# A change to a kernel

A Trainium2 kernel in raw Bass. Each change is traced through the code before it is run; then its result is given, and at the end why.

## The inputs

From the reference program:

~~~python
kernel_name = 'mk_metaformer_d2_conv_nhwc512_r4_e36d92'
~~~

The reference program's inputs, by name, type and shape:

~~~text
x: float32 [8, 32, 64, 128]
L0_conv_w1r: float32 [32, 32, 32, 32]
L0_conv_w1i: float32 [32, 32, 32, 32]
L0_conv_w2r: float32 [32, 32, 32, 32]
L0_conv_w2i: float32 [32, 32, 32, 32]
L1_conv_lin_w: float32 [4, 128, 128]
L1_conv_lin_b: float32 [4, 128]
L1_conv_bn_g: float32 [4, 128]
L1_conv_bn_b: float32 [4, 128]
L1_conv_bn_m: float32 [4, 128]
L1_conv_bn_v: float32 [4, 128]
L1_ffn_Wg: float32 [128, 8]
L1_ffn_bg: float32 [8]
L1_ffn_W1: float32 [8, 128, 512]
L1_ffn_b1: float32 [8, 512]
L1_ffn_W2: float32 [8, 256, 128]
L1_ffn_b2: float32 [8, 128]
~~~

## The kernel

This version passes the check below. Parts that the changes do not touch are left out, as marked.

~~~python
from contextlib import ExitStack
import numpy as np
import concourse.bass as bass
from concourse import mybir
F32 = mybir.dt.float32
F32R = mybir.dt.float32r
BF16 = mybir.dt.bfloat16
I32 = mybir.dt.int32
U32 = mybir.dt.uint32
ALU = mybir.AluOpType
ACT = mybir.ActivationFunctionType
AXX = mybir.AxisListType.X
P = 128
B, H, W, C = 8, 32, 64, 128
HP = H // 2
G = 4
L, M = 64, 32
L2 = L // 2
O = 32
# ... lines 20 to 24 left out
E, DFF = 8, 256
PAIRS = E * (E - 1) // 2
SLOT_TILES = 156
SCALE, SHIFT, WA, WB, OFFA, OFFB, ROW = range(C, C + 7)
XW = C + 8
# ... lines 30 to 35 left out
def spectral_tables():
# ... lines 37 to 63 left out
    inv[:, M] = 0.0
    inv_bd = np.zeros((P, 2 * C), np.float32)
    inv_bd[:64, :C] = inv_bd[64:, C:] = inv.T
    return {
        "identity": np.eye(P, dtype=np.float32),
        "first_rank": np.tile(16.0 - np.arange(16), (P, NT)).astype(np.float32),
        "expert_number": np.tile(np.arange(E), (P, NT)).astype(np.float32),
        "pair_number": np.tile(np.arange(PAIRS), (P, 1)).astype(np.float32),
        "token_row": (np.arange(NTILES)[None, :] * P + np.arange(P)[:, None]).astype(np.int32),
        "token_before": np.triu(np.ones((P, P)), 1).astype(np.float32),
        "nibble_key": np.tile(np.arange(16) - 16.0, (P, NT)).astype(np.float32),
        "head_mask": np.tile(np.kron(np.eye(HEADS), np.full((C // HEADS,) * 2, ATTN_SCALE / 2)), (1, G)).astype(np.float32),
        "legendre_analysis": ana_bd.reshape(P, M * P),
        "legendre_synthesis": syn_bd.reshape(P, M * P),
        "fourier_forward": fwd.astype(np.float32),
        "fourier_inverse": inv_bd,
    }
def build(nc, t, out):
    with ExitStack() as ctx:
        def sb(name, shape, dt=F32, at=ctx):
            return at.enter_context(nc.sbuf_tensor(name, shape, dt))
        def pb(name, shape, dt=F32, at=ctx):
            return at.enter_context(nc.psum_tensor(name, shape, dt))
        def sem(name):
            return ctx.enter_context(nc.semaphore(name))
        x_sb = sb("x_sb", [P, B * HP, XW])
        ident = sb("ident", [P, P])
        minus_half = sb("minus_half", [P, 2 * HP])
        x_view = t["x"].rearrange("b (hp ip) w c -> b (ip w) hp c", ip=2)
        slots = nc.dram_tensor("slots", [SLOT_TILES * P, XW], F32, kind="Internal").ap()
        spectral_conv(nc, t, sb, pb, sem, x_sb, ident, minus_half, x_view)
        routing = Routing(sb, sem)
        with ExitStack() as a:
            weights = spiking_weights(nc, t, sb, pb, sem, ident, minus_half, a, routing)
            opcode_and_spikes(nc, t, sb, pb, sem, x_sb, ident, minus_half, weights, slots, routing)
        experts(nc, t, sb, pb, sem, x_sb, ident, slots, routing, out)
class Routing:
# ... lines 101 to 110 stand in the diff
        self.s_raw = sem("f_raw_weights")
        self.s_placed = sem("r_placed")
        self.s_sc = sem("rows_scattered")
    def scatter(self, nc, slots, x_sb, w, q):
        tile = (q // 2) * HP + w * 2 + q % 2
        at = self.pos[:, w * NT + q:w * NT + q + 1]
        nc.gpsimd.indirect_dma_start(slots, bass.IndirectOffsetOnAxis(at, 0), x_sb[:, tile, :], None).then_inc(self.s_sc, 16)
class Chain:
    def __init__(self, eng, s, base=0):
        self.eng, self.s, self.n, self.base = eng, s, 0, base
    def link(self, ins):
        self.n += 1
        ins.then_inc(self.s, 1)
        self.eng.wait_ge(self.s, self.base + self.n)
def moments(nc, chain, st, tmp, eps, sign=1.0):
    nc.vector.tensor_tensor(tmp[:, 0, :], st[:, :, 1], st[:, :, 4], ALU.add)
    nc.vector.tensor_tensor(tmp[:, 2, :], st[:, :, 2], st[:, :, 5], ALU.add)
    chain.link(nc.vector.tensor_tensor(tmp[:, 1, :], st[:, :, 1], st[:, :, 4], ALU.subtract))
    nc.vector.tensor_scalar(tmp[:, 0, :], tmp[:, 0, :], 0.5 * sign, None, ALU.mult)
    chain.link(nc.vector.scalar_tensor_tensor(tmp[:, 1, :], tmp[:, 1, :], 0.25, tmp[:, 1, :], ALU.mult, ALU.mult))
    chain.link(nc.vector.scalar_tensor_tensor(tmp[:, 2, :], tmp[:, 2, :], 1.0 / C, tmp[:, 1, :], ALU.mult, ALU.add))
    return nc.vector.tensor_scalar(tmp[:, 2, :], tmp[:, 2, :], eps, None, ALU.add)
def layer_norm_stats(nc, chain, st, tmp, src, n, eps, sign=1.0):
    for q in range(n):
        ins = nc.vector.bn_stats(st[:, q, :], src(q))
    chain.link(ins)
    return moments(nc, chain, st, tmp, eps, sign)
LN_LINKS = 4
def inverse_deviation(nc, tmp, minus_half):
    return nc.gpsimd.tensor_tensor(tmp[:, 3, :], tmp[:, 2, :], minus_half[:, 0:tmp.shape[2]], ALU.pow)
def spectral_conv(nc, t, sb, pb, sem, x_sb, ident, minus_half, x_view):
    spectral_w = [t["L0_conv_w1r"], t["L0_conv_w1i"], t["L0_conv_w2r"], t["L0_conv_w2i"]]
    coef = nc.dram_tensor("coefficients", [2, M // MQ, H, L, MQ * RB], F32, kind="Internal").ap()
    mixed = nc.dram_tensor("mixed", [2, NCH, P, M * 16], F32, kind="Internal").ap()
    with ExitStack() as both:
        wc = sb("wc", [P, 2, O, LQ, M], at=both)
        s_w = [sem("mix_weights_0"), sem("mix_weights_1")]
# ... lines 148 to 153 left out
        with ExitStack() as a:
# ... lines 155 to 184 left out
            with nc.Block() as block:
# ... lines 186 to 205 left out
                def _(dve):
# ... lines 207 to 211 left out
                    def normalise(pair, k):
# ... lines 213 to 215 left out
                        for q in range(HP):
                            ins = nc.vector.tensor_scalar(y[:, k, q, :], x_sb[:, bass.ds(b * HP + q, 1), 0:C],
                                                          tmp[:, k, 0, q:q + 1], tmp[:, k, 3, q:q + 1],
                                                          ALU.subtract, ALU.mult)
# ... lines 220 to 315 left out
        with ExitStack() as a:
# ... lines 317 to 340 left out
            with nc.Block() as block:
# ... lines 342 to 405 left out
                def _(pe):
                    pe.sem_inc(s_mm, 2)
                    with pe.Fori(0, NCH // 2) as pair:
                        for k in range(2):
# ... lines 410 to 415 left out
                            for l in range(LQ):
                                for m in range(M):
                                    half, col = m // (M // 2), (m % (M // 2)) * O
                                    ins = nc.tensor.matmul(ps_m[32 * l:32 * l + 32, k, half, col:col + O],
# ... lines 420 to 522 left out
                        for g in range(2):
                            n = (pair * 2 + k) * 2 + g
                            dve.wait_ge(s_y, n + 3)
                            for bank in range(2):
                                rows = x_sb[:, bass.ds(n * 2 * G + bank * G, G), 0:C]
                                ins = nc.vector.tensor_tensor(
                                    rows, rows, ps_y[:, g, bank * 2:bank * 2 + 2].rearrange("p q (j c) -> p (q j) c", j=2), ALU.add)
                            ins.then_inc(s_yfree, 1)
def split3(nc, chain, parts, x, rest):
    chain.link(nc.vector.tensor_copy(parts[0], x))
    chain.link(nc.vector.tensor_tensor(rest, x, parts[0], ALU.subtract))
    chain.link(nc.vector.tensor_copy(parts[1], rest))
    return nc.vector.tensor_tensor(parts[2], rest, parts[1], ALU.subtract)
def spiking_weights(nc, t, sb, pb, sem, ident, minus_half, keep, routing):
    wqkv = sb("wqkv", [P, 3 * C], at=keep)
    wo = sb("wo", [P, 3, C], BF16, at=keep)
    bias = sb("bias", [P, 4 * C], BF16, at=keep)
    ones = sb("ones", [P, P], BF16, at=keep)
    with ExitStack() as a:
        lw = sb("lw", [P, 4, C], at=a)
        par = sb("par", [P, 5, 4], at=a)
        col = sb("col", [P, 3, 4], at=a)
        bpart = sb("bpart", [P, 4, 3], at=a)
        bhalf = sb("bhalf", [P, 3, 4], BF16, at=a)
        rest = sb("rest", [P, C], at=a)
        rest4 = sb("rest4", [P, 4], at=a)
        ps_w = pb("ps_w", [P, 4 * C], at=a)
        ps_b = pb("ps_b", [3, 4 * C], at=a)
        s_load = sem("w_loaded")
        s_chain = sem("w_chain")
        s_var = sem("w_variance")
        s_rstd = sem("w_inverse_deviation")
        s_scaled = sem("w_scaled")
        s_t = sem("w_transposed")
        with nc.Block() as block:
            @block.sync
            def _(sp):
                sp.dma_start(lw[:, :, :], t["L1_conv_lin_w"].rearrange("i d c -> d i c")).then_inc(s_load, 16)
# ... lines 561 to 569 stand in the diff
                pool.wait_ge(s_var, 1)
                nc.gpsimd.tensor_tensor(col[:, 0, :], col[:, 0, :], minus_half[:, 0:4], ALU.pow).then_inc(s_rstd, 1)
            @block.vector
            def _(dve):
                chain = Chain(dve, s_chain)
                dve.wait_ge(s_load, 96)
                nc.vector.memset(bias[:, :], 0.0)
                nc.vector.memset(ones[:, :], 0.0)
                nc.vector.tensor_scalar(col[:, 0, :], par[:, 4, :], 1e-5, None, ALU.add).then_inc(s_var, 1)
                dve.wait_ge(s_rstd, 1)
                nc.vector.memset(ones[0:3, :], 1.0)
                nc.vector.tensor_tensor(col[:, 1, :], par[:, 1, :], col[:, 0, :], ALU.mult)
                chain.link(nc.vector.tensor_tensor(col[:, 2, :], par[:, 0, :], par[:, 3, :], ALU.subtract))
                chain.link(nc.vector.tensor_tensor(col[:, 2, :], col[:, 2, :], col[:, 1, :], ALU.mult))
                chain.link(nc.vector.tensor_tensor(col[:, 2, :], col[:, 2, :], par[:, 2, :], ALU.add))
                chain.link(nc.vector.tensor_scalar(col[:, 2, :], col[:, 2, :], 0.5, None, ALU.mult))
                for i in range(4):
                    ins = nc.vector.tensor_scalar(lw[:, i, :], lw[:, i, :], col[:, 1, i:i + 1], 0.5, ALU.mult, ALU.mult)
# ... lines 588 to 594 stand in the diff
                nc.vector.tensor_copy(bias[0:3, :], ps_b[:, :])
                split3(nc, chain, [wo[:, n, :] for n in range(3)], ps_w[:, 3 * C:4 * C], rest[:, :])
            @block.tensor
            def _(pe):
                pe.wait_ge(s_scaled, 1)
                for i in range(4):
                    nc.tensor.transpose(ps_w[:, i * C:(i + 1) * C], lw[:, i, :], ident[:, :])
                for i in range(4):
                    ins = nc.tensor.transpose(ps_b[:, i * C:(i + 1) * C], bpart[:, i, :], ident[:, :])
                ins.then_inc(s_t, 1)
    return wqkv, wo, bias, ones
def opcode_and_spikes(nc, t, sb, pb, sem, x_sb, ident, minus_half, weights, slots, routing):
    wqkv, wo, bias, ones = weights
    xv = x_sb[:, :, 0:C].rearrange("p (b i j) c -> p b i j c", b=B, j=2)
    def payload(k, v):
        return x_sb[:, :, k].rearrange("p (b i j) -> p b i j", b=B, j=2)[:, :, v, :]
    def by_batch(row):
        return row.rearrange("p (b j) -> p b j", j=2)
    with ExitStack() as a:
        rank = sb("rank", [P, NT, 16], at=a)
        key = sb("key", [P, NT, 16], at=a)
        mask = sb("mask", [P, G * C], at=a)
        st = sb("e_st", [P, NT, 6], at=a)
        st2 = sb("e_st2", [P, NT, 6], at=a)
        tmp = sb("e_tmp", [P, 2, 4, NT], at=a)
        u = sb("u", [P, NT, C], at=a)
        win = sb("win", [P, 3, NT, 16], at=a)
        first = sb("first", [P, 3, NT], at=a)
        fl = sb("fl", [P, 4, NT], at=a)
        ints = sb("ints", [P, 10, NT], I32, at=a)
        flt = sb("flt", [P, 4, NT], at=a)
        eq = sb("eq", [P, 2, NT, 16], at=a)
        z = sb("z", [P, NT, C], at=a)
        zT = sb("zT", [P, NT, P], at=a)
        v1 = sb("v1", [P, 2, 2, 3 * C], at=a)
        r1 = sb("r1", [P, 2, 3 * C], at=a)
        spk = sb("spk", [P, B, 2, 3 * C], BF16, at=a)
        kvm = sb("kvm", [P, 2, 2, G * C], BF16, at=a)
# ... lines 633 to 642 left out
        wg = sb("wg", [P, E], at=a)
        bg = sb("bg", [P, E], at=a)
        num = sb("num", [P, NT, E], at=a)
        pair_no = sb("pair_no", [P, PAIRS], at=a)
        before_f = sb("before_f", [P, P], at=a)
        before = sb("before", [P, P], BF16, at=a)
# ... lines 649 to 652 left out
        lg = sb("lg", [P, NT, E], at=a)
        first_pick = sb("first_pick", [P, NT, E], at=a)
        low = sb("low", [P, NT, E], at=a)
# ... lines 656 to 679 left out
        ps_log, ps_rank = ps_q[:, 0, 0, 0:NT * E], ps_q[:, 1, 0, 0:(NT + 1) * PAIRS]
# ... lines 681 to 691 left out
        s_placed = routing.s_placed
# ... lines 693 to 730 left out
        def rows_of(act, i, out, n):
            for q in range(NT):
                ins = nc.scalar.activation(out[:, q, :], tile(i)(q), ACT.Identity,
                                           bias=tmp[:, n, 1, q:q + 1], scale=tmp[:, n, 3, q:q + 1])
# ... lines 735 to 741 left out
        def ffn_flags(dve, i):
# ... lines 743 to 745 left out
            for n, lo in enumerate((16, 20, 24)):
                ins = nc.vector.scalar_tensor_tensor(win[:, n], u[:, :, lo:lo + 16], 0.5, rank[:, :, :], ALU.is_gt, ALU.mult)
# ... lines 748 to 756 left out
        def ffn_shift(dve, i):
            chain = Chain(dve, s_chain, i * PREP_LINKS + FLAG_LINKS)
            lo, hi, sa, val, shl, shr, res, rlo, rhi = (ints[:, n, :] for n in range(9))
            chain.link(nc.vector.scalar_tensor_tensor(val, hi, 4, lo, ALU.logical_shift_left, ALU.bitwise_or))
# ... lines 761 to 770 left out
            for n in range(2):
                ins = nc.vector.tensor_tensor(eq[:, n], key[:, :, :], flt[:, 2 + n, :].unsqueeze(2).broadcast_to([P, NT, 16]),
# ... lines 773 to 775 left out
        def ffn_add(dve, i):
            chain = Chain(dve, s_chain, i * PREP_LINKS + FFN_LINKS - ADD_LINKS)
            for n, lo in enumerate((32, 36)):
                part = u[:, :, lo:lo + 16]
# ... lines 780 to 793 left out
        def route_scale(dve, v):
            dve.wait_ge(s_rrstd, v + 1)
            nc.vector.tensor_copy(payload(SCALE, v), by_batch(r_tmp[:, 3, :]))
            nc.vector.scalar_tensor_tensor(payload(SHIFT, v), by_batch(r_tmp[:, 0, :]), -1.0, by_batch(r_tmp[:, 3, :]), ALU.mult, ALU.mult)\
                .then_inc(s_rn, 1)
        def route_choose(dve, v):
# ... lines 800 to 802 left out
            wide = lambda x: x.unsqueeze(2).broadcast_to([P, NT, E])
            chain.link(nc.vector.tensor_tensor(lg[:, :, :], ps_log.rearrange("p (q e) -> p q e", e=E),
                                               bg[:, :].unsqueeze(1).broadcast_to([P, NT, E]), ALU.add))
            def largest(n):
# ... lines 807 to 809 left out
                chain.link(nc.vector.scalar_tensor_tensor(low[:, :, :], low[:, :, :], float(E), num[:, :, :], ALU.mult, ALU.add))
# ... lines 811 to 817 left out
            chain.link(nc.vector.tensor_scalar(pair[:, 2, :], pair[:, 0, :], -0.5, E - 1.5, ALU.mult, ALU.add))
            chain.link(nc.vector.tensor_tensor(pair[:, 2, :], pair[:, 2, :], pair[:, 0, :], ALU.mult))
            chain.link(nc.vector.scalar_tensor_tensor(pair[:, 2, :], pair[:, 2, :], -1.0, pair[:, 1, :], ALU.add, ALU.add))
            nc.vector.tensor_tensor(chosen[:, 0:NT, :], pair_no[:, :].unsqueeze(1).broadcast_to([P, NT, PAIRS]),
                                    pair[:, 2, :].unsqueeze(2).broadcast_to([P, NT, PAIRS]), ALU.is_equal).then_inc(s_ch, 1)
            assert chain.n == CHOOSE_LINKS, chain.n
        def route_place(dve, v):
            chain = Chain(dve, s_rchain, v * R_LINKS + 1 + LN_LINKS + CHOOSE_LINKS)
            wide = lambda x: x.unsqueeze(1).broadcast_to([P, NT, PAIRS])
# ... lines 827 to 835 left out
            chain.link(nc.vector.tensor_tensor(start[:, :], upto[:, 1, 16:], fresh[:, :], ALU.subtract))
# ... lines 837 to 839 left out
            nc.vector.tensor_tensor(back[:, :], opened[:, :], start[:, :], ALU.subtract)
# ... lines 841 to 848 left out
            nc.vector.tensor_tensor(end[:, 1, :], end[:, 0, :], opened[:, :], ALU.subtract)
            chain.link(nc.vector.tensor_reduce(spot[:, :], place[:, 0], AXX, ALU.add))
            chain.link(nc.vector.scalar_tensor_tensor(end[:, 1, :], fresh[:, :], 0.0, end[:, 1, :], ALU.is_gt, ALU.mult))
            nc.vector.tensor_copy(routing.pos[:, bass.ds(v * NT, NT)], spot[:, :]).then_inc(s_placed, 1)
# ... lines 853 to 861 left out
        def route_logits(pe, v):
            pe.wait_ge(s_rz, v * 4 + 4)
            for q in range(NT):
                ins = nc.tensor.matmul(ps_log[:, q * E:(q + 1) * E], zT[:, q, :], wg[:, :], start=True, stop=True)
# ... lines 866 to 873 left out
        def route_rows(act, v):
            act.wait_ge(s_rn, v + 1)
            for q in range(NT):
                at = (q // 2) * HP + v * 2 + q % 2
                at = slice(at, at + 1) if isinstance(at, int) else bass.ds(at, 1)
                ins = nc.scalar.activation(r_y[:, q, :], xv[:, q // 2, v, q % 2, :], ACT.Identity,
                                           bias=x_sb[:, at, SHIFT], scale=x_sb[:, at, SCALE])
# ... lines 881 to 886 left out
        def neurons(dve, i, ahead=None, statistics_of=None, route=None):
# ... lines 888 to 915 left out
            def masked(bp):
                dve.wait_ge(s_kv, i * 4 + bp + 1 + 1)
                dve.wait_ge(s_o, i * B + max(2 * bp - 2, 0) + 1)
                for ip in range(2):
                    ins = nc.vector.tensor_tensor(kvm[:, bp % 2, ip], ps_kv[:, ip], mask[:, :], ALU.mult)
# ... lines 921 to 961 left out
        def project(pe, i):
            for b in range(B):
# ... lines 964 to 969 left out
                for j in range(2):
                    q = 2 * b + j
                    dst = ps_q[:, b % 2, j]
                    nc.tensor.matmul(dst[:, 0:P], wqkv[:, 0:C], zT[:, q, :], start=True, stop=False)
                    nc.tensor.matmul(dst[:, 0:P], bias[:, 0:C], ones[:, :], start=False, stop=True)
                    nc.tensor.matmul(dst[:, P:3 * P], zT[:, q, :], wqkv[:, C:3 * C], start=True, stop=False)
                    ins = nc.tensor.matmul(dst[:, P:3 * P], ones[:, :], bias[:, C:3 * C], start=False, stop=True)
                ins.then_inc(s_qkv, 1)
        def attend(pe, i, beside=None):
            def key_values(bp):
                pe.wait_ge(s_spk, i * B + 2 * bp + 2 + 1)
                pe.wait_ge(s_kvm, i * 4 + bp + 1)
                for n in range(4):
                    b, j = 2 * bp + n // 2, n % 2
# ... lines 984 to 998 left out
            def output(b):
                pe.wait_ge(s_so, i * B + b + 1 + 1)
                pe.wait_ge(s_vy, i * B + b + 1)
                for j in range(2):
# ... lines 1003 to 1005 left out
                    ins = nc.tensor.matmul(ps_y[:, j * C:(j + 1) * C], ones[:, :], bias[:, 3 * C:4 * C],
# ... lines 1007 to 1038 left out
        def scatter(pool, w, q):
# ... lines 1040 to 1044 left out
            routing.scatter(nc, slots, x_sb, w, q)
# ... lines 1046 to 1055 left out
        def gap_of(pool, v):
            pool.wait_ge(s_ch, v + 1)
            nc.gpsimd.tensor_tensor(gap[:, :], top[:, 1], top[:, 0], ALU.subtract).then_inc(s_gap, 1)
        SHARE_LINKS = 5
        def pay(pool, v):
# ... lines 1061 to 1063 left out
            chain.link(nc.gpsimd.tensor_tensor(rise[:, :], lead[:, 1, :], lead[:, 0, :], ALU.subtract))
            for n, op in enumerate((ALU.is_gt, ALU.is_lt, ALU.is_gt)):
                nc.gpsimd.tensor_scalar(order[:, n, :], rise[:, :], 0.0, None, op)
            pool.wait_ge(s_exp, v + 1)
            chain.link(nc.gpsimd.tensor_scalar(total[:, :], power[:, :], 1.0, None, ALU.add))
            chain.link(nc.gpsimd.tensor_tensor(share[:, 0, :], total[:, :], inverse[:, :], ALU.pow))
            chain.link(nc.gpsimd.tensor_tensor(share[:, 1, :], power[:, :], share[:, 0, :], ALU.mult))
            nc.gpsimd.tensor_tensor(shares[:, 0], share[:, :, :], order[:, 0:2, :], ALU.mult)
            chain.link(nc.gpsimd.tensor_tensor(shares[:, 1], share[:, :, :], order[:, 1:3, :], ALU.mult))
            nc.gpsimd.tensor_tensor(payload(WA, v), by_batch(shares[:, 0, 0, :]), by_batch(shares[:, 0, 1, :]), ALU.add)
            nc.gpsimd.tensor_tensor(payload(WB, v), by_batch(shares[:, 1, 0, :]), by_batch(shares[:, 1, 1, :]), ALU.add)\
                .then_inc(s_paid, 1)
            assert chain.n == SHARE_LINKS
        def scale_shift(pool, n, s, i):
            inverse_deviation(nc, tmp[:, n], minus_half).then_inc(s, 1)
            pool.wait_ge(s, i * 2 + 1)
            nc.gpsimd.tensor_tensor(tmp[:, n, 1, :], tmp[:, n, 0, :], tmp[:, n, 3, :], ALU.mult).then_inc(s, 1)
        def deviation(pool, i):
            pool.wait_ge(s_var, i + 1)
            scale_shift(pool, 0, s_rstd, i)
        def deviation_2(pool, i):
            pool.wait_ge(s_var2, i + 1)
            scale_shift(pool, 1, s_rstd2, i)
        with nc.Block() as block:
            @block.sync
            def _(sp):
                sp.dma_start(rank[:, :, :], t["first_rank"].rearrange("p (q k) -> p q k", k=16)).then_inc(s_const, 16)
                sp.dma_start(key[:, :, :], t["nibble_key"].rearrange("p (q k) -> p q k", k=16)).then_inc(s_const, 16)
                sp.dma_start(mask[:, :], t["head_mask"]).then_inc(s_const, 16)
                sp.dma_start(wg[:, :], t["L1_ffn_Wg"]).then_inc(s_const, 16)
                sp.dma_start(bg[:, :], t["L1_ffn_bg"].rearrange("(a e) -> a e", a=1).broadcast_to([P, E])).then_inc(s_const, 16)
                sp.dma_start(num[:, :, :], t["expert_number"].rearrange("p (q e) -> p q e", e=E)).then_inc(s_const, 16)
                sp.dma_start(pair_no[:, :], t["pair_number"]).then_inc(s_const, 16)
                sp.dma_start(before_f[:, :], t["token_before"]).then_inc(s_const, 16)
                sp.wait_ge(s_zero, 2)
                part = SLOT_TILES // 4
                for n in range(4):
                    sp.dma_start(slots.rearrange("(q p) c -> p q c", p=P)[:, n * part:(n + 1) * part, :],
# ... lines 1102 to 1113 stand in the diff
                sp.wait_ge(s_clear, 16 * 4)
            @block.vector
            def _(dve):
                for s in (s_z, s_v, s_kvm, s_vo, s_vy):
                    dve.sem_inc(s, 1)
                dve.sem_inc(s_rchain, 1)
                dve.sem_inc(s_ranked, 1)
                dve.sem_inc(s_paid, 1)
                nc.vector.memset(zero[:, :], 0.0).then_inc(s_zero, 1)
                dve.wait_ge(s_zero, 1)
                nc.vector.memset(zero[:, ROW:ROW + 1].bitcast(I32), TOKENS).then_inc(s_zero, 1)
                nc.vector.memset(every[:, :], 1.0)
                nc.vector.memset(chosen[:, :, :], 0.0)
                nc.vector.memset(fill[:, :], 0.0)
                nc.vector.memset(opened[:, :], 0.0)
                nc.vector.memset(base[:, :], 0.0)
                nc.vector.memset(upto[:, :, :], 0.0)
                statistics(dve, 0)
                dve.wait_ge(s_const, 128)
                nc.vector.tensor_copy(before[:, :], before_f[:, :]).then_inc(s_set, 1)
                dve.wait_ge(s_set, 1)
                ffn_flags(dve, 0)
                statistics(dve, 1)
                ffn_shift(dve, 0)
                ffn_add(dve, 0)
                z_statistics(dve, 0)
                neurons(dve, 0, ahead=1, statistics_of=2)
                with dve.Fori(1, NP2 - 2) as i:
                    neurons(dve, i, ahead=i + 1, statistics_of=i + 2, route=i - 1)
                neurons(dve, NP2 - 2, ahead=NP2 - 1, route=NP2 - 3)
                neurons(dve, NP2 - 1, route=NP2 - 2)
                v = NP2 - 1
                route_stats(dve, v)
                route_scale(dve, v)
                route_choose(dve, v)
                route_place(dve, v)
            @block.gpsimd
            def _(pool):
# ... lines 1152 to 1160 left out
                for i in range(NP2):
# ... lines 1162 to 1169 left out
                    if i:
                        pay(pool, i - 1)
# ... lines 1172 to 1176 left out
                pay(pool, v)
# ... lines 1178 to 1195 left out
                with act.Fori(1, NP2 - 2) as i:
                    major(i)
                    route_rows(act, i - 1)
                    route_major(act, i - 1)
                    z_rows(act, i + 1)
                    exponential(i - 1)
                    ffn_rows(act, i + 2)
                for i in range(NP2 - 2, NP2):
                    major(i)
                    route_rows(act, i - 1)
                    route_major(act, i - 1)
                    if i == NP2 - 2:
                        z_rows(act, i + 1)
                    exponential(i - 1)
                route_rows(act, NP2 - 1)
                route_major(act, NP2 - 1)
                exponential(NP2 - 1)
            @block.tensor
            def _(pe):
                for s in (s_tr, s_qkv, s_kv, s_o, s_y):
                    pe.sem_inc(s, 1)
                pe.wait_ge(s_set, 1)
                turn(pe, 0)
                project(pe, 0)
                attend(pe, 0)
                with pe.Fori(1, NP2) as i:
                    turn(pe, i)
                    project(pe, i)
                    attend(pe, i, beside=i - 1)
                for g in range(4):
                    route_turn(pe, NP2 - 1, NP2 - 1, g)
                route_logits(pe, NP2 - 1)
                route_rank(pe, NP2 - 1)
def experts(nc, t, sb, pb, sem, x_sb, ident, slots, routing, out):
    STEPS, SLOTS, RES = 3 * G, 3, 6
    TURNS = SLOT_TILES // STEPS
    out_rows = out.rearrange("b h w c -> (b h w) c")
# ... lines 1233 to 1238 stand in the diff
        pay = sb("pay", [P, SLOTS, G, XW], at=a)
        index = sb("index", [P, SLOTS, G], U32, at=a)
        u = sb("u_rows", [P, SLOTS, G * P], at=a)
        uTh = sb("uTh", [P, SLOTS, G * P], F32R, at=a)
        uTl = sb("uTl", [P, SLOTS, G * P], F32R, at=a)
        sil = sb("sil", [P, 2, 2, DFF], at=a)
        act_rows = sb("act_rows", [P, 2, 2, DFF], at=a)
        aT = sb("aT", [P, 2, 2 * DFF], at=a)
        part = sb("part", [P, 2, C], at=a)
        res = sb("res", [P, RES, C], at=a)
        ps_h = pb("ps_h", [P, 2, 2, 2 * DFF], at=a)
        ps_a = pb("ps_a", [P, 2 * DFF], at=a)
# ... lines 1251 to 1256 stand in the diff
        s_in = [sem(f"slot_rows_{k}") for k in range(SLOTS)]
        s_beat = sem("f_beat")
        s_prep = sem("slot_normalised")
        s_turn = sem("slot_transposed")
        s_uh = sem("slot_upper")
        s_ul = sem("slot_rest")
        s_h = sem("slot_hidden")
        s_sil = sem("slot_silu")
        s_act = sem("slot_gated")
        s_at = sem("slot_gated_transposed")
        s_ac = sem("slot_gated_copied")
        s_y = sem("slot_expert_out")
        s_part = sem("slot_first_added")
        s_o = sem("slot_result")
        s_out = [sem(f"result_scattered_{k}") for k in range(RES)]
        def need(eng, s, value):
            if not isinstance(value, int) or value > 0:
                eng.wait_ge(s, value)
        def one(at):
            return slice(at, at + 1) if isinstance(at, int) else bass.ds(at, 1)
        with nc.Block() as block:
            @block.sync
            def _(sp):
                def load(i, m):
# ... lines 1281 to 1286 stand in the diff
                for m in range(SLOTS):
                    load(0, m)
                with sp.Fori(1, TURNS) as i:
                    for m in range(SLOTS):
                        load(i, m)
                for k in range(RES):
                    sp.wait_ge(s_out[k], SLOT_TILES // RES * 16)
            @block.gpsimd
            def _(pool):
                def prepare(i, m):
                    g = i * SLOTS + m
                    pool.wait_ge(s_in[m], i * 16 + 16)
                    need(pool, s_turn, g - 2)
                    for q in range(G):
                        n = (m - SLOTS) * G + q
# ... lines 1302 to 1308 stand in the diff
                    n = i * STEPS + m
                    pool.wait_ge(s_o, n + 1)
                    pool.sem_inc(s_beat, 1)
                    at = index[:, (m // G) % SLOTS, m % G:m % G + 1]
                    nc.gpsimd.indirect_dma_start(out_rows, bass.IndirectOffsetOnAxis(at, 0), res[:, m % RES, :], None,
                                                 bounds_check=TOKENS - 1, oob_is_err=False).then_inc(s_out[m % RES], 16)
                def turn(i, head=False, last=False):
                    for m in range(STEPS):
                        if m % G == 0 and not (last and m == STEPS - G):
                            prepare(i + (m + G) // STEPS, (m // G + 1) % SLOTS)
                        if m >= 3 or not head:
                            scatter(i, m - 3)
                v = NP2 - 1
                pool.wait_ge(routing.s_placed, v + 1)
                for q in range(NT):
                    routing.scatter(nc, slots, x_sb, v, q)
                prepare(0, 0)
                turn(0, head=True)
                with pool.Fori(1, TURNS - 1) as i:
                    turn(i)
                turn(TURNS - 1, last=True)
                for m in range(3):
# ... lines 1331 to 1341 stand in the diff
                    dve.wait_ge(s_uh, g + 1)
                    nc.vector.tensor_tensor(uTl[:, m], ps_u[:, :], uTh[:, m].bitcast(F32), ALU.subtract).then_inc(s_ul, 1)
                def gated(n, k):
                    dve.wait_ge(s_sil, n + 1)
                    need(dve, s_at, n - 1)
                    nc.vector.tensor_tensor(act_rows[:, k], ps_h[:, k, :, DFF:], sil[:, k], ALU.mult).then_inc(s_act, 1)
                def first_part(i, m):
                    n, k, row = i * STEPS + m, m % 2, pay[:, (m // G) % SLOTS, m % G]
                    dve.wait_ge(s_y, n + 1)
                    nc.vector.scalar_tensor_tensor(part[:, k, :], ps_y[:, k, 0:C], row[:, WA:WA + 1], row[:, 0:C],
                                                   ALU.mult, ALU.add).then_inc(s_part, 1)
                def result(i, m):
                    n, k, row = i * STEPS + m, m % 2, pay[:, (m // G) % SLOTS, m % G]
                    dve.wait_ge(s_part, n + 1)
                    need(dve, s_out[m % RES], (i * (STEPS // RES) + m // RES) * 16)
                    nc.vector.scalar_tensor_tensor(res[:, m % RES, :], ps_y[:, k, C:2 * C], row[:, WB:WB + 1], part[:, k, :],
                                                   ALU.mult, ALU.add).then_inc(s_o, 1)
                def turn(i, head=False, last=False):
                    for m in range(STEPS):
                        gated(i * STEPS + m, m % 2)
                        if m >= 2 or not head:
                            first_part(i, m - 2)
                        if m % G == 2 and not (last and m > STEPS - G):
                            rest(i + (m + G) // STEPS, (m // G + 1) % SLOTS)
                        if m >= 2 or not head:
                            result(i, m - 2)
                rest(0, 0)
                turn(0, head=True)
                with dve.Fori(1, TURNS - 1) as i:
                    turn(i)
                turn(TURNS - 1, last=True)
                for m in range(2):
                    first_part(TURNS, m - 2)
# ... lines 1375 to 1382 stand in the diff
                    act.wait_ge(s_turn, g + 1)
                    need(act, s_h, (g - 2) * G)
                    nc.scalar.activation(uTh[:, m], ps_u[:, :], ACT.Copy).then_inc(s_uh, 1)
                def silu(n, k):
                    act.wait_ge(s_h, n + 1)
                    need(act, s_act, n - 1)
                    nc.scalar.activation(sil[:, k], ps_h[:, k, :, 0:DFF], ACT.Silu).then_inc(s_sil, 1)
                def copied(n, k):
                    act.wait_ge(s_at, n + 1)
                    need(act, s_y, n - 1)
                    nc.scalar.activation(aT[:, k, :], ps_a[:, :], ACT.Copy).then_inc(s_ac, 1)
                def turn(i, head=False, last=False):
                    for m in range(STEPS):
                        n = i * STEPS + m
                        silu(n, m % 2)
                        if m >= 1 or not head:
                            copied(n - 1, (m - 1) % 2)
                        if m % G == 2 and not (last and m > STEPS - G):
                            upper(i + (m + G) // STEPS, (m // G + 1) % SLOTS)
                upper(0, 0)
                turn(0, head=True)
                with act.Fori(1, TURNS - 1) as i:
                    turn(i)
                turn(TURNS - 1, last=True)
                copied(SLOT_TILES - 1, 1)
            @block.tensor
            def _(pe):
                def transposes(i, m):
                    g = i * SLOTS + m
                    pe.wait_ge(s_prep, g + 1)
                    need(pe, s_ul, g)
                    for q in range(G):
                        ins = nc.tensor.transpose(ps_u[:, q * P:(q + 1) * P], u[:, m, q * P:(q + 1) * P], ident[:, :])
                    ins.then_inc(s_turn, 1)
                def offsets(where, tile):
                    at = slice(tile, tile + G) if isinstance(tile, int) else bass.ds(tile, G)
                    pe.load(where, table[0:1, at].rearrange("a t e -> a (t e)"))
                    return [pe.snap(r, min_val=0, max_val=(E - 1) * C) for r in where]
                def hidden(i, m, at):
                    n, j, q, k = i * STEPS + m, m // G, m % G, m % 2
                    if q == 0:
                        pe.wait_ge(s_ul, i * SLOTS + j + 1)
                    need(pe, s_act, n - 1)
                    hi, lo = uTh[:, j, q * P:(q + 1) * P], uTl[:, j, q * P:(q + 1) * P]
                    for e in range(2):
# ... lines 1428 to 1435 stand in the diff
                    need(pe, s_ac, n)
                    for h in range(4):
                        ins = nc.tensor.transpose(ps_a[:, h * P:(h + 1) * P], act_rows[:, k, h // 2, (h % 2) * P:(h % 2 + 1) * P],
                                                  ident[:, :])
                    ins.then_inc(s_at, 1)
                def expert_out(n, k, at):
                    pe.wait_ge(s_ac, n + 1)
                    need(pe, s_o, n - 1)
                    for e in range(2):
                        dst, col = ps_y[:, k, e * C:(e + 1) * C], bass.ds(at[e], C)
# ... lines 1446 to 1452 stand in the diff
                def turn(i, head=False, last=False):
                    for m in range(STEPS):
                        n = i * STEPS + m
                        if m % G == 0:
                            at = offsets(ahead, n)
                        if m % G == 2:
                            at_out = offsets(behind, n - 2)
                        elif m == 0 and not head:
                            at_out = [pe.snap(r, min_val=0, max_val=(E - 1) * C) for r in behind]
                        hidden(i, m, at[2 * (m % G):2 * (m % G) + 2])
                        if m >= 1 or not head:
                            turn_gated(n - 1, (m - 1) % 2)
                        if m % G == 2 and not (last and m > STEPS - G):
                            transposes(i + (m + G) // STEPS, (m // G + 1) % SLOTS)
                        if m >= 2 or not head:
# ... lines 1468 to 1475 stand in the diff
                with pe.Fori(1, TURNS - 1) as i:
                    turn(i)
                turn(TURNS - 1, last=True)
                n = SLOT_TILES
                at_out = [pe.snap(r, min_val=0, max_val=(E - 1) * C) for r in behind]
                turn_gated(n - 1, 1)
                expert_out(n - 2, 0, at_out[4:6])
                expert_out(n - 1, 1, at_out[6:8])
_CONSTANTS = spectral_tables()
_OUT = ((B, H, W, C), "float32")
def kernel(**inputs):
    import concourse.bacc as bacc
    from concourse.bass_utils import run_bass_kernel_spmd
    nc = bacc.Bacc("TRN2", target_bir_lowering=False, num_devices=1)
    arrays, tensors = {}, {}
    for name, a in {**inputs, **_CONSTANTS}.items():
        a = np.ascontiguousarray(a)
        arrays[f"in_{name}"] = a
        tensors[name] = nc.dram_tensor(f"in_{name}", a.shape, mybir.dt.from_np(a.dtype), kind="ExternalInput").ap()
    out = nc.dram_tensor("out_dram", _OUT[0], F32, kind="ExternalOutput").ap()
    build(nc, tensors, out)
    r = run_bass_kernel_spmd(nc, [arrays], core_ids=[0])
    return r.results[0]["out_dram"]
~~~

## The check

Each version is built for the chip and then run in the instruction-level simulator with its race detector on. The run must end, and the outputs must be finite and agree with the reference within bounds. A version can fail by a data race, a semaphore race, a deadlock, NaN or inf, wrong values, a read of memory that it has not written, or a refusal by the build. The simulator fills memory that was never written with NaN and refuses most reads of bytes that still belong to an earlier tile.

## Change 1, to the kernel above

~~~diff
--- before.py
+++ after.py
@@ -101,10 +101,10 @@
     def __init__(self, sb, sem):
         self.pos = sb("r_pos", [P, NTILES], U32)
         self.raw = sb("r_raw", [P, 6, E * C])
-        self.bias = sb("r_bias", [P, 5, E * C], BF16)
-        self.braw = sb("r_bias_raw", [5 * E, P])
-        self.bpart = sb("r_bias_part", [5 * E, 3, P], BF16)
-        self.brest = sb("r_bias_rest", [5 * E, P])
+        self.bias = sb("r_bias", [P, E * C], BF16)
+        self.braw = sb("r_bias_raw", [E, P])
+        self.bpart = sb("r_bias_part", [E, 3, P], BF16)
+        self.brest = sb("r_bias_rest", [E, P])
         self.s_braw = sem("bias_raw")
         self.s_bias = sem("bias_rows")
         self.s_bzero = sem("bias_rows_zeroed")
@@ -561,9 +561,7 @@
                 for n, name in enumerate(("lin_b", "bn_g", "bn_b", "bn_m", "bn_v")):
                     with nc.allow_non_contiguous_dma(reason="512 parameters, once"):
                         sp.dma_start(par[:, n, :], t[f"L1_conv_{name}"].rearrange("i d -> d i")).then_inc(s_load, 16)
-                for k in range(4):
-                    sp.dma_start(routing.braw[k * E:(k + 1) * E, :], t["L1_ffn_b1"][:, k * P:(k + 1) * P]).then_inc(routing.s_braw, 16)
-                sp.dma_start(routing.braw[4 * E:5 * E, :], t["L1_ffn_b2"]).then_inc(routing.s_braw, 16)
+                sp.dma_start(routing.braw[:, :], t["L1_ffn_b2"]).then_inc(routing.s_braw, 16)
             @block.gpsimd
             def _(pool):
                 nc.gpsimd.memset(routing.bias[:, :], 0.0).then_inc(routing.s_bzero, 1)
@@ -588,7 +586,7 @@
                 chain.link(ins)
                 chain.link(split3(nc, chain, [bhalf[:, n, :] for n in range(3)], col[:, 2, :], rest4[:, :]))
                 nc.vector.tensor_copy(bpart[:, :, :].rearrange("p i n -> p n i"), bhalf[:, :, :]).then_inc(s_scaled, 1)
-                dve.wait_ge(routing.s_braw, 5 * 16)
+                dve.wait_ge(routing.s_braw, 16)
                 chain.link(split3(nc, chain, [routing.bpart[:, n, :] for n in range(3)], routing.braw[:, :], routing.brest[:, :]))
                 dve.wait_ge(s_t, 1)
                 nc.vector.tensor_copy(wqkv[:, :], ps_w[:, 0:3 * C])
@@ -1102,12 +1100,13 @@
                                  zero[:, :].unsqueeze(1).broadcast_to([P, part, XW])).then_inc(s_clear, 16)
                 sp.wait_ge(routing.s_bzero, 1)
                 for n in range(3):
-                    for k in range(5):
-                        sp.dma_start(routing.bias[n:n + 1, k, :].rearrange("a (e f) -> a e f", f=P),
-                                     routing.bpart[k * E:(k + 1) * E, n, :]).then_inc(routing.s_bias, 16)
+                    sp.dma_start(routing.bias[n:n + 1, :].rearrange("a (e f) -> a e f", f=P),
+                                 routing.bpart[:, n, :]).then_inc(routing.s_bias, 16)
                 for k in range(4):
-                    sp.dma_start(routing.raw[:, k, :].rearrange("p (e f) -> p e f", e=E),
-                                 t["L1_ffn_W1"][:, :, k * C:(k + 1) * C].rearrange("e c f -> c e f")).then_inc(routing.s_raw, 16)
+                    sp.dma_start(routing.raw[0:C - 1, k, :].rearrange("p (e f) -> p e f", e=E),
+                                 t["L1_ffn_W1"][:, 0:C - 1, k * C:(k + 1) * C].rearrange("e c f -> c e f")).then_inc(routing.s_raw, 16)
+                    sp.dma_start(routing.raw[C - 1:C, k, :].rearrange("p (e f) -> p e f", e=E),
+                                 t["L1_ffn_b1"][:, k * C:(k + 1) * C].rearrange("(a e) f -> a e f", a=1)).then_inc(routing.s_raw, 16)
                 for k in range(2):
                     sp.dma_start(routing.raw[:, 4 + k, :].rearrange("p (e f) -> p e f", e=E),
                                  t["L1_ffn_W2"][:, k * P:(k + 1) * P, :].rearrange("e f c -> f e c")).then_inc(routing.s_raw, 16)
@@ -1233,6 +1232,7 @@
     slot_rows = slots.rearrange("(g q p) c -> p g q c", q=G, p=P)
     with ExitStack() as a:
         wp = sb("wp", [P, 2, 4, E * C], F32R, at=a)
+        last = sb("w_last", [C - 1, 4, E * C], at=a)
         raw, bp = routing.raw, routing.bias
         ones = sb("m_ones", [P, P], BF16, at=a)
         table = sb("table", [1, SLOT_TILES, 2], I32, at=a)
@@ -1251,6 +1251,8 @@
         ps_u = pb("ps_u", [P, G * P], at=a)
         ps_y = pb("ps_y3", [P, 2, 512], at=a)
         s_ones = sem("f_ones_set")
+        s_last = [sem(f"f_last_channel_loaded_{k}") for k in range(4)]
+        s_folded = sem("f_weights_less_last")
         s_wh = sem("f_weights_upper")
         s_wl = sem("f_weights_rest")
         s_table = sem("f_table_loaded")
@@ -1281,6 +1283,10 @@
                     g = i * SLOTS + m
                     need(sp, s_o, (g - 2) * G)
                     sp.dma_start(pay[:, m:m + 1], slot_rows[:, one(g)]).then_inc(s_in[m], 16)
+                for k in range(4):
+                    sp.dma_start(last[:, k, :].rearrange("p (e f) -> p e f", e=E),
+                                 t["L1_ffn_W1"][:, C - 1, k * C:(k + 1) * C].rearrange("(a e) f -> a e f", a=1)
+                                 .broadcast_to([C - 1, E, C])).then_inc(s_last[k], 16)
                 sp.wait_ge(routing.s_sc, NTILES * 16)
                 sp.dma_start(table[:, :, :], slots.rearrange("(t p) c -> p t c", p=P)[0:1, :, OFFA:OFFB + 1].bitcast(I32))\
                     .then_inc(s_table, 16)
@@ -1302,7 +1308,7 @@
                         need(pool, s_out[n % RES], (i * (STEPS // RES) + n // RES + 1) * 16)
                     pool.sem_inc(s_beat, 1)
                     for q in range(G):
-                        nc.gpsimd.tensor_scalar(u[:, m, q * P:(q + 1) * P], pay[:, m, q, 0:C], pay[:, m, q, SCALE:SCALE + 1],
+                        nc.gpsimd.tensor_scalar(u[:, m, q * P:(q + 1) * P - 1], pay[:, m, q, 0:C - 1], pay[:, m, q, SCALE:SCALE + 1],
                                                 pay[:, m, q, SHIFT:SHIFT + 1], ALU.mult, ALU.add)
                     nc.gpsimd.tensor_copy(index[:, m, :], pay[:, m, :, ROW].bitcast(U32)).then_inc(s_prep, 1)
                 def scatter(i, m):
@@ -1331,11 +1337,19 @@
                     scatter(TURNS, m - 3)
             @block.vector
             def _(dve):
-                nc.vector.memset(ones[:, :], 0.0).then_inc(s_ones, 1)
-                for k in range(4):
+                def split(k):
                     dve.wait_ge(s_wh, k + 1)
                     nc.vector.tensor_tensor(wp[:, 1, k], raw[:, k], wp[:, 0, k].bitcast(F32), ALU.subtract).then_inc(s_wl, 1)
-                dve.wait_ge(s_ones, 1)
+                nc.vector.memset(ones[:, :], 0.0).then_inc(s_ones, 1)
+                nc.vector.memset(u[:, :, :].rearrange("p m (q c) -> p (m q) c", c=P)[:, :, C - 1], 1.0).then_inc(s_ones, 1)
+                dve.wait_ge(routing.s_raw, 160)
+                for k in range(4):
+                    dve.wait_ge(s_last[k], 16)
+                    nc.vector.tensor_tensor(raw[0:C - 1, k], raw[0:C - 1, k], last[:, k], ALU.subtract).then_inc(s_folded, 1)
+                    if k:
+                        split(k - 1)
+                split(3)
+                dve.wait_ge(s_ones, 2)
                 nc.vector.memset(ones[0:3, :], 1.0).then_inc(s_ones, 1)
                 def rest(i, m):
                     g = i * SLOTS + m
@@ -1375,8 +1389,8 @@
                     result(TURNS, m - 2)
             @block.scalar
             def _(act):
-                act.wait_ge(routing.s_raw, 96)
                 for k in range(4):
+                    act.wait_ge(s_folded, k + 1)
                     nc.scalar.activation(wp[:, 0, k], raw[:, k], ACT.Copy).then_inc(s_wh, 1)
                 def upper(i, m):
                     g = i * SLOTS + m
@@ -1428,8 +1442,7 @@
                         dst, col = ps_h[:, k, e], bass.ds(at[e], C)
                         nc.tensor.matmul(dst, hi, wp[:, 0, :, col], start=True, stop=False)
                         nc.tensor.matmul(dst, hi, wp[:, 1, :, col], start=False, stop=False)
-                        nc.tensor.matmul(dst, lo, wp[:, 0, :, col], start=False, stop=False)
-                        ins = nc.tensor.matmul(dst, ones[:, :], bp[:, 0:4, col], start=False, stop=True)
+                        ins = nc.tensor.matmul(dst, lo, wp[:, 0, :, col], start=False, stop=True)
                     ins.then_inc(s_h, 1)
                 def turn_gated(n, k):
                     pe.wait_ge(s_act, n + 1)
@@ -1446,7 +1459,7 @@
                         for h in range(2):
                             nc.tensor.matmul(dst, aT[:, k, (2 * e + h) * P:(2 * e + h + 1) * P], raw[:, 4 + h, col],
                                              start=(h == 0), stop=False)
-                        ins = nc.tensor.matmul(dst, ones[:, :], bp[:, 4, col], start=False, stop=True)
+                        ins = nc.tensor.matmul(dst, ones[:, :], bp[:, col], start=False, stop=True)
                     ins.then_inc(s_y, 1)
                 ahead = [pe.alloc_register(f"hidden_at_{k}") for k in range(2 * G)]
                 behind = [pe.alloc_register(f"out_at_{k}") for k in range(2 * G)]
@@ -1468,8 +1481,8 @@
                             q = (m - 2) % G
                             expert_out(n - 2, m % 2, at_out[2 * q:2 * q + 2])
                 pe.wait_ge(s_wl, 4)
-                pe.wait_ge(routing.s_bias, 15 * 16)
-                pe.wait_ge(s_ones, 2)
+                pe.wait_ge(routing.s_bias, 3 * 16)
+                pe.wait_ge(s_ones, 3)
                 transposes(0, 0)
                 pe.wait_ge(s_table, 16)
                 turn(0, head=True)
~~~

### Trace

1. Hunks, in order.
 - Routing: `bias` shrinks to [P, E*C]; `braw`, `bpart`, `brest` shrink to E rows.
 - spiking_weights, SP: one DMA of b2 into `braw`; s_braw now gets 16.
 - spiking_weights, Vector: wait on s_braw becomes 16.
 - opcode_and_spikes, SP: three bias DMAs; W1 goes to `raw[0:C - 1, k]`, b1 to `raw[C - 1:C, k]`; s_raw count changes.
 - experts: new `last` [127, 4, 1024] F32, semaphores s_last[0..3], s_folded; four SP DMAs.
 - Pool prepare: writes 127 columns of each `u` block.
 - Vector: memset of column 127 of `u`, fold of `raw`, reordered `split`.
 - Scalar: waits on s_folded. PE: hidden bias matmul gone, `bp[:, col]`, waits 3*16 and 3.

2. Algebra. Does dropping channel 127 keep u @ W1? `route_scale` writes SCALE = r_tmp[3] and SHIFT = -r_tmp[0] * r_tmp[3], that is, rstd and minus mean times rstd, so the 128 values x*scale+shift sum to zero up to fp32 rounding. Then u_127 = -(sum of the others), and u @ W1 = sum over c<127 of u_c (W_c - W_127). The fold `raw[0:C - 1, k] - last[:, k]` forms precisely that difference, with `last` carrying row `C - 1` broadcast over 127 partitions. Row 127 of the product is 1 * b1. The left-out route_stats could matter, but the sign used in SHIFT fits only a mean in r_tmp[0]. The residue is around 1e-6 times a weight. The identity holds.

3. Empty slots. The `zero` fill has SCALE = SHIFT = 0, so the first 127 columns are 0 and column 127 is 1. The hidden row is b1, as it was with the bias matmul. Those rows carry ROW = TOKENS and are skipped by the bounds check.

4. Precision of the split. Column 127 of u transposes to partition 127 of ps_u. `uTh` there is 1.0 and `uTl` is 1 - 1 = 0. The product is hi*wp[0] + hi*wp[1] + lo*wp[0], so b1 enters as its upper plus its rest. The three-term bf16 bias gave similar accuracy. The difference of two weights costs one fp32 rounding. No value issue.

5. Small bias path. `braw` [8,128] receives b2 [8,128], one DMA, 16; Vector waits 16. `split3` fills bpart [8,3,128]. SP issues n = 0,1,2: destination `routing.bias[n:n + 1, :]` viewed as [1,8,128], source `bpart[:, n, :]` of 8*128 elements, 1024 on each side. Total 48, PE waits 48. Rows 3..127 hold the Pool memset zeros, ordered by `sp.wait_ge(routing.s_bzero, 1)`. `bp[:, col]` is [128,128], matching the 128-column dst. Closed.

6. s_raw. For k = 0..3 two DMAs each, 8*16 = 128; W2 adds 2*16 = 32; total 160. Vector has `dve.wait_ge(routing.s_raw, 160)`, the full sum, so no partial completion can satisfy it. Shapes: raw[0:127,k] as [127,8,128] against W1[:,0:127,..] as [127,8,128]; row 127 as [1,8,128] against b1 [8,128] viewed [1,8,128]. The Trainium skill's DMA page warns that 127 partitions may land on one engine: 127*8 = 1016 descriptors plus one, far below 65,535. Slow, but complete.

7. `last`. The source is [8,128] viewed [1,8,128], broadcast to [127,8,128]; a source may repeat. Each DMA has its own semaphore, with `dve.wait_ge(s_last[k], 16)` before use. Vector reads `last[:, k]`, 127 partitions from 0, all written. The parameter `last=False` of the `turn` functions shadows the name only inside them; the fold and the SP loop lie outside. Could the SP DMAs be held behind something? They come before `sp.wait_ge(routing.s_sc, ...)`, so no.

8. Order of the fold on Vector, ACT and PE. k=0: the fold increments s_folded to 1. ACT at `act.wait_ge(s_folded, 1)` copies all 128 rows of raw[:,0], s_wh = 1. Vector folds k=1 (s_folded 2), then split(0) waits s_wh 1. Middle trip k=2: fold, then split(1) waits s_wh 2. Last: fold k=3, split(2) waits 3, then split(3) waits 4; ACT reaches 4 after s_folded 4. There is no cycle. Is split's read of Vector's own raw write safe, given that the VectorE page says DRAIN does not secure such a read? s_wh k+1 comes from an ACT copy that waited on that fold's completion, so it is ordered. Row 127 reaches ACT through Vector's wait on 160. PE's raw[:, 4 + h] reads follow `pe.wait_ge(s_wl, 4)`, which comes after the same 160 wait. The removed ACT wait of 96 is therefore replaced transitively.

9. The fold writes in place with an identical pattern on both sides; both inputs start at partition 0, so no quadrant hazard. fp32 tensor_tensor in SBUF is legal over 127 partitions.

10. Column 127 of `u`. The view "p (m q) c" merges strides 512 and 128 into 12 entries at step 128, then takes c = 127: [128,12], bytes 508, 1020 and so on. Pool writes `q*P:(q + 1)*P - 1`, columns 0..126 of each block, so no later prepare overwrites the ones. Could Pool's prepare(0,0) race with the memset? Nothing orders them, but they touch disjoint 4-byte words; for q=0 Pool ends at byte 508, exactly where the memset element begins. The existing payload columns in x_sb are interleaved strided writes of the same kind, though this rests on exact footprints in the detector.

11. PE readers of `u`. `transposes(0, 0)` follows `pe.wait_ge(s_ones, 3)`. Increments: ones memset 1, u memset 2, then Vector waits 2 and does `ones[0:3]`, giving 3. The value 3 implies both earlier memsets are complete. PE's wait of 3 has only Vector as its source. All three m slots are filled by the one memset, so transposes(0,1) and (0,2) are covered.

12. Input columns: `pay[:, m, q, 0:C - 1]` is 127 wide, matching the output. Pool's own s_turn wait before rewriting u is unchanged.

13. PSUM group. For each e, dst = ps_h[:, k, e] is one 2 KiB bank. The first matmul has start=True, the third, `lo`, has stop=True. s_h still increments once per n on the last matmul of e=1. `ones` is still used by expert_out, whose final matmul keeps stop=True.

14. Space. Outer tensors: x_sb 69,632 + 640 for ident and minus_half; routing about 28.9 KB. Experts: wp 32,768, last 16,384, the rest about 43 KB. The total is near 191 KB against roughly 213 KB usable, more than 5 KiB clear. The opcode phase loses 8 KiB of bias.

15. Weighing. Counts (16, 48, 160, 3) agree, no wait cycle appears, shapes match, and the zero-sum identity replaces channel 127. The riskiest access is the strided memset of `u` beside Pool's unordered writes; it closes on `(q + 1) * P - 1` for disjointness and `pe.wait_ge(s_ones, 3)` for the reader. The forecast is a pass, with residual doubt in footprint exactness and left-out lines.

Verdict before the run: it passes the check (chance of passing: 87 in 100).

### Result

The version passed the check. It also gave the right result on a Trainium2 chip.

## Why change 1 passed

A near version failed with a semaphore race:

~~~text
SemaphoreRace: DVE (I-7165) waits for semaphore $198 f_last_channel_loaded >= 16, which can be met by SP (I-6716) (incremented it to 16) and also by SP (I-6719) (incremented it to 64): on hardware the wait may pass after either.
~~~

From that version to this one:

~~~diff
--- before.py
+++ after.py
@@ -1252,5 +1252,5 @@
         ps_y = pb("ps_y3", [P, 2, 512], at=a)
         s_ones = sem("f_ones_set")
-        s_last = sem("f_last_channel_loaded")
+        s_last = [sem(f"f_last_channel_loaded_{k}") for k in range(4)]
         s_folded = sem("f_weights_less_last")
         s_wh = sem("f_weights_upper")
@@ -1287,5 +1287,5 @@
                     sp.dma_start(last[:, k, :].rearrange("p (e f) -> p e f", e=E),
                                  t["L1_ffn_W1"][:, C - 1, k * C:(k + 1) * C].rearrange("(a e) f -> a e f", a=1)
-                                 .broadcast_to([C - 1, E, C])).then_inc(s_last, 16)
+                                 .broadcast_to([C - 1, E, C])).then_inc(s_last[k], 16)
                 sp.wait_ge(routing.s_sc, NTILES * 16)
                 sp.dma_start(table[:, :, :], slots.rearrange("(t p) c -> p t c", p=P)[0:1, :, OFFA:OFFB + 1].bitcast(I32))\
@@ -1345,5 +1345,5 @@
                 dve.wait_ge(routing.s_raw, 160)
                 for k in range(4):
-                    dve.wait_ge(s_last, 16 * k + 16)
+                    dve.wait_ge(s_last[k], 16)
                     nc.vector.tensor_tensor(raw[0:C - 1, k], raw[0:C - 1, k], last[:, k], ALU.subtract).then_inc(s_folded, 1)
                     if k:
~~~

The easiest place to break is the load of `last`. SP issues four DMAs with no wait between them, and Vector folds block k as soon as its block has landed. The line that keeps this right is `s_last = [sem(f"f_last_channel_loaded_{k}") for k in range(4)]`, used by `.then_inc(s_last[k], 16)` and `dve.wait_ge(s_last[k], 16)`. Each semaphore receives one DMA's 16, so the wait can only mean that `last[:, k]` is complete.

The near version put all four DMAs on one `s_last` and waited for `16 * k + 16`. Its message names the first wait, >= 16, met by SP I-6716 (to 16) or by I-6719 (to 64). The message says that the wait may pass after either, and the Trainium skill's DMA page gives the mechanism: a DMA's 16 increments arrive separately, and two DMAs in flight on one semaphore can fill each other's count. Of the old thresholds 16, 32, 48 and 64, only 64, the full sum, is sound.

The shared `routing.s_raw` is safe for that reason: 8 DMAs for W1 and b1 plus 2 for W2 give 160, and Vector waits for all 160. The bias rows likewise wait for `3 * 16`. Dropping channel 127 is sound because the normalised row sums to zero up to rounding, so its weight row can be subtracted from the others.

The trace in hindsight. The forecast was right. Step 7 decided it: "Each DMA has its own semaphore", with a wait of 16 before each fold. It did not spell out what a shared semaphore would allow, and step 15 ranked the strided memset of `u` as riskier. The recount gives 160 for `s_raw`, 48 for `s_bias`, 3 for `s_ones` and 191,248 bytes in the experts phase.

The result settles step 10's doubt about the detector's footprints, and the chip gave the right result too. Step 2 rested partly on the left-out `route_stats`, and step 4's "similar accuracy" was an estimate; both fit the passing values.

To carry over. When a change adds several DMAs in flight together and a consumer uses them one by one, check that each has its own semaphore; on a shared one, a wait proves that a particular DMA has landed only if every increment that the wait does not count is ordered after the wait or after the increments that it counts; for DMAs in flight together with no such order, that means the full sum of their increments.
